# A change to a kernel

A Trainium2 kernel in raw Bass. Each change is traced through the code before it is run; then its result is given, and at the end why.

## The inputs

From the reference program:

~~~python
kernel_name = 'mk_audio_tower_d1_tok_audfeat256_r4_7dd29d'
~~~

The reference program's inputs, by name, type and shape:

~~~text
x: float32 [16, 256, 64]
L0_tok_w: float32 [5, 1, 64]
L0_tok_b: float32 [64]
L0_tok_gamma: float32 [64]
L0_tok_beta: float32 [64]
L0_tok_alpha: float32 [64]
L0_attn_wqv_w: float32 [1536, 64]
L0_attn_wqv_b: float32 [1536]
L0_attn_wk: float32 [8, 64]
L0_attn_fanin_w: float32 [64, 64]
L0_attn_fanin_b: float32 [64]
L0_ffn_router_w1: float32 [64, 32]
L0_ffn_router_b1: float32 [32]
L0_ffn_router_w2: float32 [32, 6]
L0_ffn_router_b2: float32 [6]
L0_ffn_expert_w1: float32 [6, 64, 64]
L0_ffn_expert_b1: float32 [6, 64]
L0_ffn_expert_w2: float32 [6, 64, 64]
L0_ffn_expert_b2: float32 [6, 64]
L0_ffn_expert_w3: float32 [6, 64, 64]
L0_ffn_expert_b3: float32 [6, 64]
~~~

## The kernel

This version passes the check below. Parts that the changes do not touch are left out, as marked.

~~~python
from contextlib import ExitStack
# ... lines 2 to 7 stand in the diff
NB, T_IN, C = 16, 256, 64
TAPS = 5
T = T_IN // 2
NH = 8
P = 128
BG = 2
NG = NB // BG
GC = BG * T
TQ = 4
# ... lines 17 to 50 stand in the diff
        tmp = sb("tmp", [P, NB, C])
        tmp2 = sb("tmp2", [P, NB, C])
        small = sb("small", [P, 8, NB])
        ones = sb("ones", [P, P])
        XT = sb("XT", [P, NB, T])
        x_now = sb("x_now", [P, BG, T])
        x_next = sb("x_next", [P, BG, T])
        neg_x = sb("neg_x", [P, NB, NJ, TQ])
        neg_xw = sb("neg_xw", [P, NB, NH])
# ... lines 60 to 62 left out
        wk8 = sb("wk8", [P, NH])
# ... lines 64 to 66 left out
        qn = sb("qn", [P, NH, BG, T])
# ... lines 68 to 72 left out
        den1 = sb("den1", [P, NH, BG])
        rden = sb("rden", [P, NH, BG])
        OT = sb("OT", [P, NG, T])
# ... lines 76 to 83 stand in the diff
        ident = cst("ident")
        wq = cst("wq").rearrange("p (m n) -> p m n", m=4)
# ... lines 86 to 107 stand in the diff
        neg_x_ready = sem("neg_x_ready")
        xw_psum, xw_ready = sem("xw_psum"), sem("xw_ready")
        base_ready = sem("base_ready")
        x_copied = sem("x_copied")
        qp_ready = sem("qp_ready")
        q_ready = sem("q_ready")
        vp_ready, v_ready = sem("vp_ready"), sem("v_ready")
        win_ready = sem("win_ready")
        dve_half, act_half = sem("dve_half"), sem("act_half")
        half_free = sem("half_free")
        e_ready = sem("e_ready")
        norm_step = sem("norm_step")
# ... lines 120 to 128 stand in the diff
        h2c_ready = sem("h2c_ready")
        y_psum, result_ready, stored = sem("y_psum"), sem("result_ready"), sem("stored")
# ... lines 131 to 152 stand in the diff
            def step(ins):
                steps[0] += 1
                ins.then_inc(pool_step, 1)
                pool.wait_ge(pool_step, steps[0])
            step(nc.gpsimd.memset(ones[:], 1.0))
            step(nc.gpsimd.memset(hot[:], 0.0))
            pool.wait_ge(wk_ready, 1)
            step(nc.gpsimd.tensor_copy(hot[0:C, :, 30], abs_wk[0:C, :]))
# ... lines 161 to 167 stand in the diff
            def group(G, last):
                pool.wait_ge(vp_ready, G * BG + BG)
                flat = XT[:].rearrange("p b t -> p (b t)")
# ... lines 171 to 175 left out
                with pool.Fori(0, NJ // 2) as J:
                    for half in range(2):
                        pool.wait_ge(half_free, G * NHALF + J * 2 + (half + 1))
                        nc.gpsimd.tensor_copy(window[:, half, :, :],
                                              hot[:, :, bass.ds(J * -4 + (30 - 2 * half), 32)]).then_inc(win_ready, 1)
            pool.wait_ge(xt_ready, 4)
# ... lines 182 to 187 stand in the diff
                :, bass.ds(G * (BG * NJ * TQ) + J * (2 * TQ) + (b * NJ * TQ + half * TQ + g), 1)]
            if engine is nc.scalar:
                return nc.scalar.activation(dst, qn[:, :, b, :], ACT.Relu, bias=minus_x)
            return nc.vector.tensor_scalar(dst, qn[:, :, b, :], minus_x, 0.0, ALU.add, ALU.max)
# ... lines 192 to 198 stand in the diff
            act.wait_ge(act_in, 2)
            nc.scalar.activation(small[:, 2, :], small[:, 1, :], ACT.Sqrt).then_inc(act_out, 1)
            act.wait_ge(act_in, 3)
            nc.scalar.activation(tmp2[:], tmp[:], ACT.Relu).then_inc(act_out, 1)
            act.wait_ge(act_in, 4)
            nc.scalar.activation(tmp2[:], tmp[:], ACT.Square).then_inc(act_out, 1)
# ... lines 205 to 210 left out
            def group(G, last):
# ... lines 212 to 219 left out
                for k in range(BANKS):
                    for hd in range(HEADS_PER_BANK * k, HEADS_PER_BANK * (k + 1)):
                        for b in range(BG):
                            e = nc.scalar.activation(
                                A[:, hd, b, :], R[:, hd, b * T:(b + 1) * T], ACT.Exp, scale=-0.25,
                                bias=neg_xw[:].rearrange("p b h -> p (b h)")[:, bass.ds(G * (BG * NH) + (b * NH + hd), 1)],
                                accum_out=den[:, hd, b:b + 1])
                    e.then_inc(e_ready, 1)
                for k in range(BANKS):
                    act.wait_ge(tp_ready, G * BANKS + (k + 1))
                    nc.scalar.activation(AT[:, 2 * k:2 * k + 2, :, :],
                                         ps[:, 4 + k % 2, :].rearrange("p (h b t) -> p h b t", h=2, b=BG),
                                         ACT.Copy).then_inc(at_ready, 1)
            act.wait_ge(xw_ready, 1)
            nc.scalar.activation(small[:, 7, :], small[:, 5, :], ACT.Exp, scale=0.0)
            act.wait_ge(neg_x_ready, 8)
            with act.Fori(0, NG - 1) as G:
# ... lines 237 to 275 stand in the diff
            def step(ins):
                steps[0] += 1
                ins.then_inc(dve_step, 1)
                dve.wait_ge(dve_step, steps[0])
            def over_c(ap):
                return ap.unsqueeze(2).to_broadcast([P, NB, C])
            def over_b(ap):
                return ap.unsqueeze(1).to_broadcast([P, NB, C])
            dve.wait_ge(const_loaded, 16)
            step(nc.vector.tensor_scalar(inv_wk[:], cst("wk"), -1.0, None, ALU.mult))
            step(nc.vector.tensor_tensor(abs_wk[:], cst("wk"), inv_wk[:], ALU.max))
            step(nc.vector.tensor_scalar(abs_wk[:], abs_wk[:], TINY, None, ALU.max))
            step(nc.vector.tensor_scalar(sgn_wk[:], cst("wk"), 0.0, 2.0, ALU.is_ge, ALU.mult))
            step(nc.vector.tensor_scalar(sgn_wk[:], sgn_wk[:], -1.0, None, ALU.add))
# ... lines 290 to 311 stand in the diff
                dve.wait_ge(act_out, turn)
                step(nc.vector.reciprocal(small[:, 3, :], small[:, 2, :]))
                step(nc.vector.tensor_tensor(small[:, 3, :], small[:, 3, :], small[:, 1, :], ALU.mult))
# ... lines 315 to 327 stand in the diff
                step(nc.vector.tensor_reduce(small[:, 0, :], source, AX.X, ALU.add))
                step(nc.vector.tensor_scalar(small[:, 4, :], small[:, 0, :], 1.0 / C, None, ALU.mult))
                nc.vector.tensor_tensor(tmp[:], source, over_c(small[:, 4, :]), ALU.subtract).then_inc(act_in, 1)
                dve.wait_ge(act_out, turn)
# ... lines 332 to 350 stand in the diff
                    for bank in range(2):
                        for k in range(2):
                            hd = 4 * bank + 2 * turn + k
                            ins = nc.vector.tensor_scalar(
                                qn[:, hd, :, :],
# ... lines 356 to 370 stand in the diff
                for b in range(BG):
                    dve.wait_ge(vp_ready, G * BG + (BG + b + 1))
                    nc.vector.tensor_tensor(V[:, b, :, :], ps[:, 4 + 2 * b:6 + 2 * b, :],
                                            rw("bv").rearrange("p (d n) -> p d n", d=2), ALU.add).then_inc(v_ready, 1)
                for k in range(BANKS):
# ... lines 376 to 381 left out
                    nc.vector.tensor_tensor(A[:, hs, :, :], A[:, hs, :, :],
                                            rden[:, hs, :].unsqueeze(3).to_broadcast([P, HEADS_PER_BANK, BG, T]),
                                            ALU.mult).then_inc(a_ready, 1)
            def save_o(G):
                dve.wait_ge(o_done, G + 1)
# ... lines 387 to 413 stand in the diff
            step(nc.vector.tensor_tensor(rt[:, 4], ps[:, 6, 0:NB * NE].rearrange("p (b e) -> p b e", e=NE),
# ... lines 415 to 425 stand in the diff
            step(nc.vector.tensor_tensor(rank6[:, 0], other, mine, ALU.is_equal))
            step(nc.vector.tensor_tensor(rank6[:, 0], rank6[:, 0], lower, ALU.mult))
            step(nc.vector.tensor_tensor(rank6[:, 1], other, mine, ALU.is_gt))
# ... lines 429 to 477 stand in the diff
                        for half in range(2):
                            rows = slice(C * half, C * half + C)
                            ins = nc.tensor.matmul(ps[:, 4 + 2 * turn + half, k * GC:(k + 1) * GC],
# ... lines 481 to 489 left out
            def group(G, last):
# ... lines 491 to 527 left out
                for k in range(BANKS):
                    pe.wait_ge(at_ready, G * BANKS + (k + 1))
                    for hd in range(HEADS_PER_BANK * k, HEADS_PER_BANK * (k + 1)):
                        for d in range(2):
                            for b in range(BG):
                                attn = (AT, A)[d]
                                ins = nc.tensor.matmul(ps[C * b:C * b + C, 6, 0:T],
                                                       V[:, b, d, hd * C:(hd + 1) * C], attn[:, hd, b, :],
                                                       start=(hd == 0 and d == 0), stop=(hd == NH - 1 and d == 1),
                                                       skip_group_check=True)
# ... lines 538 to 665 stand in the diff
    arrays = _pack(inputs)
    nc = _bacc.Bacc("TRN2", target_bir_lowering=False, num_devices=1)
# ... lines 668 to 672 left out
~~~

## The check

Each version is built for the chip and then run in the instruction-level simulator with its race detector on. The run must end, and the outputs must be finite and agree with the reference within bounds. A version can fail by a data race, a semaphore race, a deadlock, NaN or inf, wrong values, a read of memory that it has not written, or a refusal by the build. The simulator fills memory that was never written with NaN and refuses most reads of bytes that still belong to an earlier tile.

## Change 1, to the kernel above

~~~diff
--- before.py
+++ after.py
@@ -2,6 +2,7 @@
 import concourse.bass as bass
 from concourse import mybir
 F32 = mybir.dt.float32
+BF16 = mybir.dt.bfloat16
 ALU = mybir.AluOpType
 ACT = mybir.ActivationFunctionType
 AX = mybir.AxisListType
@@ -17,34 +18,45 @@
 NJ = 32 // 2
 HEADS_PER_BANK = 512 // GC
 NE, RH = 6, 32
-NP = NE // 2
 TINY = 1e-30
 CONV_EPS, LN_EPS = 1e-3, 1e-5
-CHUNK_B = 4
+X_ROWS = T_IN + 4
+LOAD_G = 2
+GH = NG // 2
+PARTS = 3
+CK = PARTS * BG * NE
 COLS = {}
-_at = 0
-for _name, _n in [("ident", P), ("wq", 4 * 2 * C), ("wv", NH * C), ("wk", NH), ("bq", NH), ("fan", P),
-                  ("w1", NE * C), ("w2", NP * P), ("w3", NP * C), ("rw1", RH), ("rw2", NE), ("b1", NP),
-                  ("b2", NP), ("rb1", 1), ("b3", C), ("pick", NP * P)]:
-    COLS[_name] = (_at, _at + _n)
-    _at += _n
-NCOLS = _at
+for _names in ([("ident", P), ("conv_w", TAPS), ("wk", NH), ("bq", NH), ("wq", 4 * 2 * C), ("wv", NH * C)],
+               [("fan", P), ("rw1", BG * RH), ("rw2", BG * NE), ("rb1", 1), ("b1", NE), ("b2", NE), ("b3", P),
+                ("w1", NE * P), ("w2", NE * P), ("w3", NE * P), ("pick", NE * P)]):
+    _at = 0
+    for _name, _n in _names:
+        COLS[_name] = (len(_names) > 6, _at, _at + _n)
+        _at += _n
+    if len(_names) > 6:
+        NCOLS2 = _at
+    else:
+        NCOLS = _at
 ROWS = {}
 _at = 0
-for _name, _n in [("conv_w", TAPS * C), ("conv_b", C), ("gamma", C), ("beta", C), ("alpha", C), ("fan_b", C),
+for _name, _n in [("conv_b", 2 * C), ("gamma", C), ("beta", C), ("alpha", C), ("fan_b", C),
                   ("bv", 2 * NH * C), ("rb2", NE), ("lower", NE * NE)]:
     ROWS[_name] = (_at, _at + _n)
     _at += _n
 NROWS = _at
-def build(nc, x_pad, cols, rows, out):
+def build(nc, x_t, cols, cols2, rows, out):
     with ExitStack() as ctx:
         def sb(name, shape):
             return ctx.enter_context(nc.sbuf_tensor(name, shape, F32))
         def sem(name):
             return ctx.enter_context(nc.semaphore(name))
-        const = sb("const", [P, NCOLS])
+        const = [sb("const", [P, NCOLS]), sb("const2", [P, NCOLS2])]
         row = sb("row", [P, NROWS])
-        x5 = sb("x5", [P, NB, TAPS, C])
+        xc = sb("xc", [P, NG, X_ROWS])
+        conv = sb("conv", [P, TAPS, P])
+        pick_b = ctx.enter_context(nc.sbuf_tensor("pick_b", [P, NE * P], BF16))
+        part_b = ctx.enter_context(nc.sbuf_tensor("part_b", [P, NB * NE], BF16))
+        cwT_b = ctx.enter_context(nc.sbuf_tensor("cwT_b", [P, NG, T], BF16))
         h = sb("h", [P, NB, C])
         base = sb("base", [P, NB, C])
         xn2x = sb("xn2x", [P, NB, 2, C])
@@ -76,8 +88,8 @@
         ps = ctx.enter_context(nc.psum_tensor("ps", [P, 8, 512], F32))
         R = ps[:, 0:4, :].rearrange("p k (h n) -> p (k h) n", n=GC)
         def cst(name):
-            a, b = COLS[name]
-            return const[:, a:b]
+            k, a, b = COLS[name]
+            return const[k][:, a:b]
         def rw(name):
             a, b = ROWS[name]
             return row[:, a:b]
@@ -86,22 +98,24 @@
         wv = cst("wv")
         Dt = D[:, 0, :, :].rearrange("p g n -> p (g n)")
         Du = D[:, 1, :, :].rearrange("p g n -> p (g n)")
-        gate = Dt[:, 0:1024]
+        gate = Dt[:, 0:1024].rearrange("p (g t) -> p g t", g=NG)
         yT = Dt[:, 1024:2048].rearrange("p (g t) -> p g t", g=NG)
         X2T = Dt[:, 2048:3072].rearrange("p (g t) -> p g t", g=NG)
-        rhT = Dt[:, 3072:5120].rearrange("p (i g t) -> p i g t", i=2, g=NG)
-        cwT = Dt[:, 5120:7168].rearrange("p (i g t) -> p i g t", i=2, g=NG)
+        rhT = Dt[:, 3072:4096].rearrange("p (g t) -> p g t", g=NG)
+        cwT = Dt[:, 4096:5120].rearrange("p (g t) -> p g t", g=NG)
+        cw = Dt[:, 5120:5120 + NG * CK].rearrange("p (g k n) -> p g k n", g=NG, k=PARTS)
         H1 = Du[:, 0:1024].rearrange("p (k n) -> p k n", k=2)
         H2 = Du[:, 1024:2048].rearrange("p (k n) -> p k n", k=2)
         H2c = Du[:, 2048:3072].rearrange("p (k n) -> p k n", k=2)
         result = Du[:, 3072:4096].rearrange("p (b c) -> p b c", b=NB)
         rt = Du[:, 4096:4096 + 8 * 96].rearrange("p (k b e) -> p k b e", k=8, e=NE)
         rank6 = Du[:, 5120:5120 + 2 * 576].rearrange("p (k b e f) -> p k b e f", k=2, b=NB, e=NE)
-        const_loaded, rows_loaded = sem("const_loaded"), sem("rows_loaded")
-        x_loaded = [sem(f"x_loaded{i}") for i in range(NB // CHUNK_B)]
+        const_loaded, const2_loaded, rows_loaded = sem("const_loaded"), sem("const2_loaded"), sem("rows_loaded")
+        x_loaded = [sem(f"x_loaded{i}") for i in range(NG // LOAD_G)]
         dve_step = sem("dve_step")
         pool_step = sem("pool_step")
         wk_ready = sem("wk_ready")
+        conv_ready, conv_done = sem("conv_ready"), sem("conv_done")
         stat_ready, stat_summed = sem("stat_ready"), sem("stat_summed")
         act_in, act_out = sem("act_in"), sem("act_out")
         xn_ready, xt_psum, xt_ready = sem("xn_ready"), sem("xt_psum"), sem("xt_ready")
@@ -120,9 +134,11 @@
         a_ready = sem("a_ready")
         tp_ready, at_ready = sem("tp_ready"), sem("at_ready")
         o_done, o_saved = sem("o_done"), sem("o_saved")
+        gate_ready, centred, squared = sem("gate_ready"), sem("centred"), sem("squared")
         y_ready, fan_done = sem("y_ready"), sem("fan_done")
         x2_ready, x2t_psum, x2t_ready = sem("x2_ready"), sem("x2t_psum"), sem("x2t_ready")
         rh_psum, rh_ready, logit_psum = sem("rh_psum"), sem("rh_ready"), sem("logit_psum")
+        pick_ready = sem("pick_ready")
         cw_ready, cwt_psum, cwt_ready = sem("cw_ready"), sem("cwt_psum"), sem("cwt_ready")
         h1_psum, h1_ready = sem("h1_psum"), sem("h1_ready")
         h2_psum, h2_ready = sem("h2_psum"), sem("h2_ready")
@@ -131,22 +147,21 @@
         NHALF = 2 * NJ // 2
         BANKS = 4
         ACT_PIECES = ((0, 1), (2, 1), (3, 1))
-        CHUNKS = [(i, g) for g in range(0, NG, CHUNK_B) for i in range(2)]
-        UNITS = [(n, p) for n in range(len(CHUNKS)) for p in range(NP)]
+        UNITS = [(n, e) for n in range(2) for e in range(NE)]
+        def bs(n):
+            return slice(n * NB // 2, (n + 1) * NB // 2)
         block = ctx.enter_context(nc.Block())
         @block.sync
         def _(sp):
-            for k in range(NB // CHUNK_B):
-                b = slice(k * CHUNK_B, (k + 1) * CHUNK_B)
-                for first, n in ((0, 2), (2, 2), (4, 1)):
-                    src = x_pad[b, first:first + T_IN, :].rearrange("b (t r) c -> t b r c", r=2)[:, :, 0:n, :]
-                    sp.dma_start(x5[:, b, first:first + n, :], src).then_inc(x_loaded[k], 16)
-            for n, (i, g) in enumerate(CHUNKS):
+            for k in range(NG // LOAD_G):
+                g = slice(k * LOAD_G, (k + 1) * LOAD_G)
+                sp.dma_start(xc[:, g, :], x_t[:, g, :]).then_inc(x_loaded[k], 16)
+            sp.dma_start(const[1][:], cols2).then_inc(const2_loaded, 16)
+            for n in range(2):
                 sp.wait_ge(result_ready, n + 1)
-                view = out.rearrange("(g i) t c -> i t g c", i=2)[i, :, g:g + CHUNK_B, :]
-                mine = result.rearrange("p (g i) c -> p i g c", i=2)[:, i, g:g + CHUNK_B, :]
-                sp.dma_start(view, mine).then_inc(stored, 16)
-            sp.wait_ge(stored, 16 * len(CHUNKS))
+                b = slice(n * NB // 2, (n + 1) * NB // 2)
+                sp.dma_start(out[b].rearrange("b t c -> t b c"), result[:, b, :]).then_inc(stored, 16)
+            sp.wait_ge(stored, 32)
         @block.gpsimd
         def _(pool):
             steps = [0]
@@ -161,7 +176,7 @@
             step(nc.gpsimd.tensor_copy(hot[C:P, :, 31], abs_wk[C:P, :]))
             step(nc.gpsimd.tensor_scalar(start_w[:], abs_wk[:].unsqueeze(2).to_broadcast([P, NH, P]), -0.25, None,
                                          ALU.mult))
-            pool.wait_ge(xn_ready, 1)
+            pool.wait_ge(xn_ready, 4)
             step(nc.gpsimd.tensor_tensor(base[:], h[:], xn2x[:, :, 0, :], ALU.add))
             nc.gpsimd.tensor_tensor(base[:], base[:], rw("fan_b").unsqueeze(1).to_broadcast([P, NB, C]),
                                     ALU.add).then_inc(base_ready, 1)
@@ -182,6 +197,8 @@
             with pool.Fori(0, NG - 1) as G:
                 group(G, False)
             group(NG - 1, True)
+            pool.wait_ge(const2_loaded, 16)
+            nc.gpsimd.tensor_copy(pick_b[:], cst("pick")).then_inc(pick_ready, 1)
         def relu_piece(engine, G, J, half, g, b):
             dst = D[:, half, g, :].rearrange("p (h b t) -> p h b t", h=NH, b=BG)[:, :, b, :]
             minus_x = neg_x[:].rearrange("p b j g -> p (b j g)")[
@@ -192,7 +209,7 @@
         PIECES = [(g, b) for g in range(TQ) for b in range(BG)]
         @block.scalar
         def _(act):
-            act.dma_start(const[:], cols).then_inc(const_loaded, 16)
+            act.dma_start(const[0][:], cols).then_inc(const_loaded, 16)
             act.dma_start(row[:], rows.partition_broadcast(P)).then_inc(rows_loaded, 16)
             act.wait_ge(act_in, 1)
             nc.scalar.activation(tmp2[:], tmp[:], ACT.Square).then_inc(act_out, 1)
@@ -237,39 +254,47 @@
                 group(G, False)
             group(NG - 1, True)
             act.wait_ge(o_saved, NG)
-            nc.scalar.activation(gate, OT[:].rearrange("p g t -> p (g t)"), ACT.Exp, scale=-1.702).then_inc(act_out, 1)
+            for n in range(2):
+                gs = slice(n * GH, (n + 1) * GH)
+                nc.scalar.activation(gate[:, gs, :], OT[:, gs, :], ACT.Sigmoid, scale=1.702).then_inc(gate_ready, 1)
+            for n in range(2):
+                act.wait_ge(centred, n + 1)
+                nc.scalar.activation(tmp2[:, bs(n), :], tmp[:, bs(n), :], ACT.Square).then_inc(squared, 1)
             act.wait_ge(act_in, 6)
-            nc.scalar.activation(tmp2[:], tmp[:], ACT.Square).then_inc(act_out, 1)
+            nc.scalar.activation(small[:, 2, :], small[:, 1, :], ACT.Sqrt).then_inc(act_out, 1)
+            act.wait_ge(act_in, 6)
+            nc.scalar.activation(small[:, 7, :], small[:, 1, :], ACT.Exp, scale=0.0)
+            for n in range(2):
+                act.wait_ge(x2t_psum, n + 1)
+                nc.scalar.activation(X2T[:, n * GH:(n + 1) * GH, :],
+                                     ps[:, 2 + n, :].rearrange("p (g t) -> p g t", g=GH), ACT.Copy).then_inc(x2t_ready, 1)
+            for n in range(2):
+                act.wait_ge(rh_psum, n + 1)
+                nc.scalar.activation(rhT[0:BG * RH, n * GH:(n + 1) * GH, :],
+                                     ps[0:BG * RH, 4 + n, :].rearrange("p (g t) -> p g t", g=GH),
+                                     ACT.Relu, bias=cst("rb1")[0:BG * RH, :]).then_inc(rh_ready, 1)
             act.wait_ge(act_in, 7)
-            nc.scalar.activation(small[:, 2, :], small[:, 1, :], ACT.Sqrt).then_inc(act_out, 1)
-            for k in range(2):
-                act.wait_ge(x2t_psum, k + 1)
-                nc.scalar.activation(X2T[:, 4 * k:4 * k + 4, :],
-                                     ps[:, k, :].rearrange("p (g t) -> p g t", g=4), ACT.Copy).then_inc(x2t_ready, 1)
-            for n, (i, g) in enumerate(CHUNKS):
-                act.wait_ge(rh_psum, n + 1)
-                nc.scalar.activation(rhT[0:RH, i, g:g + CHUNK_B, :],
-                                     ps[0:RH, 2 + n, :].rearrange("p (g t) -> p g t", g=CHUNK_B),
-                                     ACT.Relu, bias=cst("rb1")[0:RH, :]).then_inc(rh_ready, 1)
+            nc.scalar.activation(rt[:, 1], rt[:, 0], ACT.Exp).then_inc(act_out, 1)
             act.wait_ge(act_in, 8)
-            nc.scalar.activation(rt[:, 1], rt[:, 0], ACT.Exp).then_inc(act_out, 1)
-            act.wait_ge(act_in, 9)
             nc.scalar.activation(rt[:, 3], rt[:, 2], ACT.Exp).then_inc(act_out, 1)
-            for k in range(4):
-                act.wait_ge(cwt_psum, k + 1)
-                nc.scalar.activation(cwT[0:NE, :, :, :].rearrange("p i g t -> p (i g t)")[:, 512 * k:512 * k + 512],
-                                     ps[0:NE, k, :], ACT.Copy).then_inc(cwt_ready, 1)
-            for u, (n, p) in enumerate(UNITS):
+            for u, (n, e) in enumerate(UNITS):
                 act.wait_ge(h1_psum, u + 1)
                 if u >= 2:
                     act.wait_ge(h2_psum, u - 1)
                 nc.scalar.activation(H1[:, u % 2, :], ps[:, u % 2, :], ACT.Relu,
-                                     bias=cst("b1")[:, p:p + 1]).then_inc(h1_ready, 1)
+                                     bias=cst("b1")[:, e:e + 1]).then_inc(h1_ready, 1)
+                if u == 0:
+                    for m in range(2):
+                        gs = slice(m * GH, (m + 1) * GH)
+                        act.wait_ge(cwt_psum, m + 1)
+                        src = ps[0:CK, 6 + m, :].rearrange("p (g t) -> p g t", g=GH)
+                        nc.scalar.activation(cwT_b[0:CK, gs, :], src, ACT.Copy).then_inc(cwt_ready, 1)
+                        nc.scalar.activation(cwT[0:CK, gs, :], src, ACT.Copy).then_inc(cwt_ready, 1)
                 act.wait_ge(h2_psum, u + 1)
                 if u >= 2:
                     act.wait_ge(h2c_ready, u - 1)
                 nc.scalar.activation(H2[:, u % 2, :], ps[:, 2 + u % 2, :], ACT.Relu,
-                                     bias=cst("b2")[:, p:p + 1]).then_inc(h2_ready, 1)
+                                     bias=cst("b2")[:, e:e + 1]).then_inc(h2_ready, 1)
         @block.vector
         def _(dve):
             steps = [0]
@@ -290,22 +315,20 @@
             step(nc.vector.reciprocal(inv_wk[:], abs_wk[:]))
             step(nc.vector.tensor_tensor(inv_wk[:], inv_wk[:], sgn_wk[:], ALU.mult))
             nc.vector.tensor_scalar(wk8[:], abs_wk[:], -0.125, None, ALU.mult).then_inc(wk_ready, 1)
-            dve.wait_ge(rows_loaded, 16)
-            for k in range(NB // CHUNK_B):
-                b = slice(k * CHUNK_B, (k + 1) * CHUNK_B)
-                dve.wait_ge(x_loaded[k], 48)
-                flat = x5[:, b, :, :].rearrange("p b k c -> p b (k c)")
-                step(nc.vector.tensor_tensor(flat, flat, rw("conv_w").unsqueeze(1).to_broadcast([P, CHUNK_B, TAPS * C]),
-                                             ALU.mult))
-                step(nc.vector.tensor_reduce(tmp[:, b, :], x5[:, b, :, :].rearrange("p b k c -> p b c k"),
-                                             AX.X, ALU.add))
-            step(nc.vector.tensor_tensor(tmp[:], tmp[:], over_b(rw("conv_b")), ALU.add))
-            nc.vector.tensor_reduce(small[:, 0, :], tmp[:], AX.X, ALU.add).then_inc(stat_ready, 1)
+            for k in range(TAPS):
+                ins = nc.vector.tensor_scalar(conv[:, k, :], ident, cst("conv_w")[:, k:k + 1], None, ALU.mult)
+            ins.then_inc(conv_ready, 1)
+            y = ps[:, 0:2, :].rearrange("p k n -> p (k n)").rearrange("p (b c) -> p b c", b=NB)
+            for k in range(2):
+                dve.wait_ge(conv_done, k + 1)
+                red = nc.vector.tensor_reduce(small[:, 0, bs(k)], y[:, bs(k), :], AX.X, ALU.add)
+            red.then_inc(stat_ready, 1)
             dve.wait_ge(stat_summed, 1)
-            step(nc.vector.tensor_scalar(small[:, 3, :], ps[:, 0, 0:NB], 1.0 / (T * C), None, ALU.mult))
-            nc.vector.tensor_tensor(tmp[:], tmp[:], over_c(small[:, 3, :]), ALU.subtract).then_inc(act_in, 1)
+            step(nc.vector.tensor_scalar(small[:, 3, :], ps[:, 2, 0:NB], 1.0 / (T * C), None, ALU.mult))
+            nc.vector.tensor_tensor(tmp[:], y, over_c(small[:, 3, :]), ALU.subtract).then_inc(act_in, 1)
             dve.wait_ge(act_out, 1)
             nc.vector.tensor_reduce(small[:, 0, :], tmp2[:], AX.X, ALU.add).then_inc(stat_ready, 1)
+            dve.wait_ge(rows_loaded, 16)
             dve.wait_ge(stat_summed, 2)
             def root(source, scale, eps, turn):
                 nc.vector.tensor_scalar(small[:, 1, :], source, scale, eps, ALU.mult, ALU.add).then_inc(act_in, 1)
@@ -315,13 +338,13 @@
                 step(nc.vector.tensor_tensor(small[:, 3, :], small[:, 3, :], small[:, 2, :], ALU.add))
                 step(nc.vector.tensor_scalar(small[:, 3, :], small[:, 3, :], 0.5, None, ALU.mult))
                 step(nc.vector.reciprocal(small[:, 5, :], small[:, 3, :]))
-            root(ps[:, 0, NB:2 * NB], 1.0 / (T * C), CONV_EPS, 2)
+            root(ps[:, 2, NB:2 * NB], 1.0 / (T * C), CONV_EPS, 2)
             step(nc.vector.tensor_tensor(h[:], over_b(rw("gamma")), over_c(small[:, 5, :]), ALU.mult))
             step(nc.vector.tensor_tensor(tmp[:], tmp[:], h[:], ALU.mult))
-            step(nc.vector.tensor_tensor(tmp[:], tmp[:], over_b(rw("beta")), ALU.add))
-            nc.vector.tensor_scalar(h[:], tmp[:], 0.0, None, ALU.min).then_inc(act_in, 1)
+            nc.vector.tensor_tensor(tmp[:], tmp[:], over_b(rw("beta")), ALU.add).then_inc(act_in, 1)
             dve.wait_ge(act_in, 3)
-            step(nc.vector.tensor_tensor(h[:], h[:], over_b(rw("alpha")), ALU.mult))
+            step(nc.vector.scalar_tensor_tensor(out=h[:], in0=tmp[:], scalar=0.0, in1=over_b(rw("alpha")),
+                                                op0=ALU.min, op1=ALU.mult))
             dve.wait_ge(act_out, 3)
             step(nc.vector.tensor_tensor(h[:], h[:], tmp2[:], ALU.add))
             def layer_norm(source, turn):
@@ -332,19 +355,19 @@
                 step(nc.vector.tensor_reduce(small[:, 0, :], tmp2[:], AX.X, ALU.add))
                 root(small[:, 0, :], 1.0 / C, LN_EPS, turn + 1)
             layer_norm(h[:], 4)
-            nc.vector.tensor_tensor(xn2x[:, :, 0, :], tmp[:], over_c(small[:, 5, :]), ALU.mult)
-            nc.vector.tensor_tensor(xn2x[:, :, 1, :], tmp[:], over_c(small[:, 5, :]), ALU.mult).then_inc(xn_ready, 1)
+            for k in range(4):
+                b = slice(4 * k, 4 * k + 4)
+                for i in range(2):
+                    ins = nc.vector.tensor_tensor(xn2x[:, b, i, :], tmp[:, b, :],
+                                                  small[:, 5, b].unsqueeze(2).to_broadcast([P, 4, C]), ALU.mult)
+                ins.then_inc(xn_ready, 1)
             for k in range(4):
                 dve.wait_ge(xt_ready, k + 1)
                 for parity in range(2):
                     half = slice(C * parity, C * parity + C)
                     src = XT[half, 4 * k:4 * k + 4, :].rearrange("p b (g j i) -> p i b j g", g=TQ, i=2)[:, parity, :, :, :]
-                    for b in range(4):
-                        ins = nc.vector.tensor_scalar(neg_x[half, 4 * k + b, :, :], src[:, b, :, :], -1.0, None,
-                                                      ALU.mult)
-                    ins.then_inc(neg_x_ready, 1)
-            dve.wait_ge(xw_psum, 1)
-            nc.vector.tensor_copy(neg_xw[:], ps[:, 4, 0:NB * NH].rearrange("p (b h) -> p b h", b=NB)).then_inc(xw_ready, 1)
+                    nc.vector.tensor_scalar(neg_x[half, 4 * k:4 * k + 4, :, :], src, -1.0, None,
+                                            ALU.mult).then_inc(neg_x_ready, 1)
             def save_q(G):
                 for turn in range(2):
                     dve.wait_ge(qp_ready, G * 2 + (turn + 1))
@@ -356,15 +379,16 @@
                                 ps[:, 4 + 2 * turn + bank, k * GC:(k + 1) * GC].rearrange("p (b t) -> p b t", b=BG),
                                 cst("bq")[:, hd:hd + 1], inv_wk[:, hd:hd + 1], ALU.add, ALU.mult)
                     ins.then_inc(q_ready, 1)
+            def pieces(G, J):
+                for half in range(2):
+                    dve.wait_ge(half_free, G * NHALF + J * 2 + (half + 1))
+                    for g, b in PIECES:
+                        if (g, b) not in ACT_PIECES:
+                            piece = relu_piece(nc.vector, G, J, half, g, b)
+                    piece.then_inc(dve_half, 1)
             def group(G, last):
-                with dve.Fori(0, NJ // 2) as J:
-                    dve.wait_ge(q_ready, G * 2 + 2)
-                    for half in range(2):
-                        dve.wait_ge(half_free, G * NHALF + J * 2 + (half + 1))
-                        for g, b in PIECES:
-                            if (g, b) not in ACT_PIECES:
-                                piece = relu_piece(nc.vector, G, J, half, g, b)
-                        piece.then_inc(dve_half, 1)
+                with dve.Fori(1, NJ // 2) as J:
+                    pieces(G, J)
                 if not last:
                     dve.wait_ge(act_half, G * NHALF + NHALF)
                     save_q(G + 1)
@@ -387,27 +411,40 @@
                 nc.vector.tensor_copy(OT[:].rearrange("p g t -> p (g t)")[:, bass.ds(G * T, T)],
                                       ps[:, 6, 0:T]).then_inc(o_saved, 1)
             save_q(0)
+            dve.wait_ge(xw_psum, 1)
+            nc.vector.tensor_copy(neg_xw[:], ps[:, 4, 0:NB * NH].rearrange("p (b h) -> p b h", b=NB)).then_inc(xw_ready, 1)
+            dve.wait_ge(q_ready, 2)
+            pieces(0, 0)
             with dve.Fori(0, NG - 1) as G:
                 group(G, False)
+                dve.wait_ge(q_ready, G * 2 + 4)
+                pieces(G + 1, 0)
                 save_o(G)
             group(NG - 1, True)
             save_o(NG - 1)
-            dve.wait_ge(act_out, 6)
-            step(nc.vector.tensor_scalar(gate, gate, 1.0, None, ALU.add))
-            step(nc.vector.reciprocal(gate, gate))
-            nc.vector.tensor_tensor(yT, OT[:], gate.rearrange("p (g t) -> p g t", g=NG), ALU.mult).then_inc(y_ready, 1)
+            for n in range(2):
+                gs = slice(n * GH, (n + 1) * GH)
+                dve.wait_ge(gate_ready, n + 1)
+                nc.vector.tensor_tensor(yT[:, gs, :], OT[:, gs, :], gate[:, gs, :], ALU.mult).then_inc(y_ready, 1)
             dve.wait_ge(base_ready, 1)
-            dve.wait_ge(fan_done, 1)
-            step(nc.vector.tensor_tensor(h[:].rearrange("p b c -> p (b c)").rearrange("p (k n) -> p k n", k=2),
-                                         base[:].rearrange("p b c -> p (b c)").rearrange("p (k n) -> p k n", k=2),
-                                         ps[:, 0:2, :], ALU.add))
+            for n in range(2):
+                dve.wait_ge(fan_done, n + 1)
+                step(nc.vector.tensor_tensor(h[:, bs(n), :], base[:, bs(n), :],
+                                             ps[:, n, :].rearrange("p (b c) -> p b c", b=NB // 2), ALU.add))
             step(nc.vector.tensor_reduce(small[:, 0, :], h[:], AX.X, ALU.add))
             step(nc.vector.tensor_scalar(small[:, 4, :], small[:, 0, :], 1.0 / C, None, ALU.mult))
-            nc.vector.tensor_tensor(tmp[:], h[:], over_c(small[:, 4, :]), ALU.subtract).then_inc(act_in, 1)
-            dve.wait_ge(act_out, 7)
-            step(nc.vector.tensor_reduce(small[:, 0, :], tmp2[:], AX.X, ALU.add))
-            root(small[:, 0, :], 1.0 / C, LN_EPS, 8)
-            nc.vector.tensor_tensor(tmp[:], tmp[:], over_c(small[:, 5, :]), ALU.mult).then_inc(x2_ready, 1)
+            for n in range(2):
+                nc.vector.tensor_tensor(tmp[:, bs(n), :], h[:, bs(n), :],
+                                        small[:, 4, bs(n)].unsqueeze(2).to_broadcast([P, NB // 2, C]),
+                                        ALU.subtract).then_inc(centred, 1)
+            for n in range(2):
+                dve.wait_ge(squared, n + 1)
+                step(nc.vector.tensor_reduce(small[:, 0, bs(n)], tmp2[:, bs(n), :], AX.X, ALU.add))
+            root(small[:, 0, :], 1.0 / C, LN_EPS, 6)
+            for n in range(2):
+                nc.vector.tensor_tensor(tmp[:, bs(n), :], tmp[:, bs(n), :],
+                                        small[:, 5, bs(n)].unsqueeze(2).to_broadcast([P, NB // 2, C]),
+                                        ALU.mult).then_inc(x2_ready, 1)
             def over_e(ap):
                 return ap.unsqueeze(2).to_broadcast([P, NB, NE])
             dve.wait_ge(logit_psum, 1)
@@ -415,11 +452,11 @@
                                          rw("rb2").unsqueeze(1).to_broadcast([P, NB, NE]), ALU.add))
             step(nc.vector.tensor_reduce(small[:, 6, :], rt[:, 4], AX.X, ALU.max))
             nc.vector.tensor_tensor(rt[:, 0], rt[:, 4], over_e(small[:, 6, :]), ALU.subtract).then_inc(act_in, 1)
-            dve.wait_ge(act_out, 9)
+            dve.wait_ge(act_out, 7)
             step(nc.vector.tensor_reduce(small[:, 6, :], rt[:, 1], AX.X, ALU.add))
             step(nc.vector.reciprocal(small[:, 7, :], small[:, 6, :]))
             nc.vector.tensor_tensor(rt[:, 2], rt[:, 1], over_e(small[:, 7, :]), ALU.mult).then_inc(act_in, 1)
-            dve.wait_ge(act_in, 9)
+            dve.wait_ge(act_in, 8)
             mine = rt[:, 2].unsqueeze(3).to_broadcast([P, NB, NE, NE])
             other = rt[:, 2].unsqueeze(2).to_broadcast([P, NB, NE, NE])
             lower = rw("lower").rearrange("p (e f) -> p e f", e=NE).unsqueeze(1).to_broadcast([P, NB, NE, NE])
@@ -429,49 +466,59 @@
             step(nc.vector.tensor_tensor(rank6[:, 0], rank6[:, 0], rank6[:, 1], ALU.add))
             step(nc.vector.tensor_reduce(rt[:, 5], rank6[:, 0], AX.X, ALU.add))
             step(nc.vector.tensor_scalar(rt[:, 6], rt[:, 5], 1.5, None, ALU.is_lt))
-            dve.wait_ge(act_out, 10)
+            dve.wait_ge(act_out, 8)
             step(nc.vector.tensor_tensor(rt[:, 6], rt[:, 6], rt[:, 3], ALU.mult))
             step(nc.vector.tensor_reduce(small[:, 6, :], rt[:, 6], AX.X, ALU.add))
             step(nc.vector.reciprocal(small[:, 7, :], small[:, 6, :]))
-            nc.vector.tensor_tensor(rt[:, 7], rt[:, 6], over_e(small[:, 7, :]), ALU.mult).then_inc(cw_ready, 1)
-            def finish_chunk(n):
-                i, g = CHUNKS[n]
-                dve.wait_ge(y_psum, NP * (n + 1))
-                where = slice(g, g + CHUNK_B)
-                nc.vector.tensor_tensor(
-                    result.rearrange("p (g i) c -> p i g c", i=2)[:, i, where, :],
-                    h[:].rearrange("p (g i) c -> p i g c", i=2)[:, i, where, :],
-                    ps[:, 6 + n % 2, 0:CHUNK_B * C].rearrange("p (g c) -> p g c", g=CHUNK_B),
-                    ALU.add).then_inc(result_ready, 1)
-            for u, (n, p) in enumerate(UNITS):
+            step(nc.vector.tensor_tensor(rt[:, 7], rt[:, 6], over_e(small[:, 7, :]), ALU.mult))
+            pair = rt[:, 7].rearrange("p (g i) e -> p g (i e)", i=BG)
+            part = part_b[:].rearrange("p (g n) -> p g n", g=NG)
+            step(nc.vector.tensor_copy(part, pair))
+            step(nc.vector.tensor_copy(cw[:, :, 0, :], part))
+            step(nc.vector.tensor_tensor(pair, pair, cw[:, :, 0, :], ALU.subtract))
+            step(nc.vector.tensor_copy(part, pair))
+            step(nc.vector.tensor_copy(cw[:, :, 1, :], part))
+            nc.vector.tensor_tensor(cw[:, :, 2, :], pair, cw[:, :, 1, :], ALU.subtract).then_inc(cw_ready, 1)
+            for u, (n, e) in enumerate(UNITS):
                 dve.wait_ge(h2_ready, u + 1)
                 if u >= 2:
                     dve.wait_ge(y_psum, u - 1)
                 nc.vector.tensor_tensor(H2c[:, u % 2, :], H2[:, u % 2, :], ps[:, 4 + u % 2, :],
                                         ALU.mult).then_inc(h2c_ready, 1)
-                if p == 0 and n >= 1:
-                    finish_chunk(n - 1)
-            finish_chunk(len(CHUNKS) - 1)
+                if u in (NE + 1, len(UNITS) - 1):
+                    dve.wait_ge(y_psum, NE * (n + 1) if u > NE + 1 else NE)
+                    done = n if u > NE + 1 else 0
+                    nc.vector.tensor_tensor(result[:, bs(done), :], h[:, bs(done), :],
+                                            ps[:, 6 + done, :].rearrange("p (b c) -> p b c", b=NB // 2),
+                                            ALU.add).then_inc(result_ready, 1)
         @block.tensor
         def _(pe):
             pe.sem_inc(half_free, 2)
             pe.sem_inc(vp_ready, BG)
             pe.wait_ge(pool_step, 1)
+            pe.wait_ge(conv_ready, 1)
+            pe.wait_ge(rows_loaded, 16)
+            for g in range(NG):
+                if g % LOAD_G == 0:
+                    pe.wait_ge(x_loaded[g // LOAD_G], 16)
+                where = ps[:, g // GH, (g % GH) * P:(g % GH + 1) * P]
+                for k in range(TAPS):
+                    nc.tensor.matmul(where, xc[:, g, k:k + T_IN:2], conv[:, k, :],
+                                     start=(k == 0 and g % GH == 0), stop=False, skip_group_check=True)
+                ins = nc.tensor.matmul(where, ones[0:1, :], rw("conv_b")[0:1, :], start=False, stop=True,
+                                       skip_group_check=True)
+                if g % GH == GH - 1:
+                    ins.then_inc(conv_done, 1)
             for k in range(2):
                 pe.wait_ge(stat_ready, k + 1)
-                nc.tensor.matmul(ps[:, 0, k * NB:(k + 1) * NB], ones[:], small[:, 0, :], start=(k == 0), stop=True,
+                nc.tensor.matmul(ps[:, 2, k * NB:(k + 1) * NB], ones[:], small[:, 0, :], start=(k == 0), stop=True,
                                  skip_group_check=True).then_inc(stat_summed, 1)
-            pe.wait_ge(xn_ready, 1)
             for b in range(NB):
+                pe.wait_ge(xn_ready, b // 4 + 1)
                 ins = nc.tensor.transpose(ps[:, b // 4, (b % 4) * T:(b % 4 + 1) * T],
                                           xn2x[:, b, :, :].rearrange("p i c -> p (i c)"), ident)
                 if b % 4 == 3:
                     ins.then_inc(xt_psum, 1)
-            pe.wait_ge(xt_ready, 4)
-            for b in range(NB):
-                ins = nc.tensor.matmul(ps[:, 4, b * NH:(b + 1) * NH], XT[0:C, b, :], wk8[0:C, :],
-                                       start=(b == 0), stop=True, skip_group_check=True)
-            ins.then_inc(xw_psum, 1)
             def project_q(x):
                 for turn in range(2):
                     for k in range(2):
@@ -538,128 +585,135 @@
                 ins.then_inc(o_done, 1)
                 if not last:
                     pe.wait_ge(o_saved, G + 1)
-            pe.wait_ge(xw_ready, 1)
+            pe.wait_ge(xt_ready, 1)
             project_q(XT[:, 0:BG, :])
+            pe.wait_ge(q_ready, 1)
+            pe.wait_ge(xt_ready, 4)
+            for b in range(NB):
+                ins = nc.tensor.matmul(ps[:, 4, b * NH:(b + 1) * NH], XT[0:C, b, :], wk8[0:C, :],
+                                       start=(b == 0), stop=True, skip_group_check=True)
+            ins.then_inc(xw_psum, 1)
             pe.wait_ge(pool_step, 5)
             start_distances(0)
+            pe.wait_ge(xw_ready, 1)
             with pe.Fori(0, NG - 1) as G:
                 group(G, False)
             group(NG - 1, True)
-            pe.wait_ge(y_ready, 1)
+            pe.wait_ge(const2_loaded, 16)
+            for n in range(2):
+                pe.wait_ge(y_ready, n + 1)
+                for g in range(GH):
+                    ins = nc.tensor.matmul(ps[:, n, g * P:(g + 1) * P], yT[:, n * GH + g, :], cst("fan"),
+                                           start=(g == 0), stop=True, skip_group_check=True)
+                ins.then_inc(fan_done, 1)
+            for n in range(2):
+                pe.wait_ge(x2_ready, n + 1)
+                for g in range(GH):
+                    b = BG * (n * GH + g)
+                    ins = nc.tensor.transpose(ps[:, 2 + n, g * P:(g + 1) * P],
+                                              tmp[:, b:b + BG, :].rearrange("p b c -> p (b c)"), ident)
+                ins.then_inc(x2t_psum, 1)
+            for n in range(2):
+                pe.wait_ge(x2t_ready, n + 1)
+                nc.tensor.matmul(ps[0:BG * RH, 4 + n, :], cst("rw1"), X2T[:, n * GH:(n + 1) * GH, :],
+                                 start=True, stop=True).then_inc(rh_psum, 1)
             for g in range(NG):
-                ins = nc.tensor.matmul(ps[:, g // 4, (g % 4) * P:(g % 4 + 1) * P], yT[:, g, :], cst("fan"),
-                                       start=(g % 4 == 0), stop=True, skip_group_check=True)
-            ins.then_inc(fan_done, 1)
-            pe.wait_ge(x2_ready, 1)
-            for g in range(NG):
-                ins = nc.tensor.transpose(ps[:, g // 4, (g % 4) * P:(g % 4 + 1) * P],
-                                          tmp[:, BG * g:BG * g + BG, :].rearrange("p b c -> p (b c)"), ident)
-                if g % 4 == 3:
-                    ins.then_inc(x2t_psum, 1)
-            for n, (i, g) in enumerate(CHUNKS):
-                pe.wait_ge(x2t_ready, g // 4 + 1)
-                half = slice(C * i, C * i + C)
-                nc.tensor.matmul(ps[0:RH, 2 + n, :], cst("rw1")[half, :], X2T[half, g:g + CHUNK_B, :],
-                                 start=True, stop=True).then_inc(rh_psum, 1)
-            for b in range(NB):
-                g, i = b // 2, b % 2
-                pe.wait_ge(rh_ready, (g // 4) * 2 + i + 1)
-                ins = nc.tensor.matmul(ps[:, 6, b * NE:(b + 1) * NE], rhT[0:RH, i, g, :], cst("rw2")[0:RH, :],
-                                       start=(b == 0), stop=True, skip_group_check=True)
+                pe.wait_ge(rh_ready, g // GH + 1)
+                ins = nc.tensor.matmul(ps[:, 6, g * BG * NE:(g + 1) * BG * NE], rhT[0:BG * RH, g, :],
+                                       cst("rw2")[0:BG * RH, :], start=(g == 0), stop=True, skip_group_check=True)
             ins.then_inc(logit_psum, 1)
-            pe.wait_ge(cw_ready, 1)
-            for i in range(2):
-                for g in range(NG):
-                    n = i * NG + g
-                    ins = nc.tensor.transpose(ps[0:NE, n // 4, (n % 4) * T:(n % 4 + 1) * T], rt[:, 7, 2 * g + i, :], ident)
-                    if n % 4 == 3:
-                        ins.then_inc(cwt_psum, 1)
-            pe.wait_ge(cwt_ready, 4)
             def first_layer(u):
-                n, p = UNITS[u]
-                i, g = CHUNKS[n]
-                half = slice(C * i, C * i + C)
+                n, e = UNITS[u]
                 if u >= 2:
                     pe.wait_ge(h1_ready, u - 1)
-                nc.tensor.matmul(ps[:, u % 2, :], cst("w1")[half, p * P:(p + 1) * P], X2T[half, g:g + CHUNK_B, :],
+                nc.tensor.matmul(ps[:, u % 2, :], cst("w1")[:, e * P:(e + 1) * P], X2T[:, n * GH:(n + 1) * GH, :],
                                  start=True, stop=True).then_inc(h1_psum, 1)
             def second_layer(u):
-                n, p = UNITS[u]
-                i, g = CHUNKS[n]
+                n, e = UNITS[u]
                 if u >= 2:
                     pe.wait_ge(h2c_ready, u - 1)
-                nc.tensor.matmul(ps[:, 4 + u % 2, :], cst("pick")[0:NE, p * P:(p + 1) * P],
-                                 cwT[0:NE, i, g:g + CHUNK_B, :], start=True, stop=True)
+                nc.tensor.matmul(ps[:, 4 + u % 2, :], pick_b[0:CK, e * P:(e + 1) * P],
+                                 cwT_b[0:CK, n * GH:(n + 1) * GH, :], start=True, stop=True)
                 pe.wait_ge(h1_ready, u + 1)
-                nc.tensor.matmul(ps[:, 2 + u % 2, :], cst("w2")[:, p * P:(p + 1) * P], H1[:, u % 2, :],
+                nc.tensor.matmul(ps[:, 2 + u % 2, :], cst("w2")[:, e * P:(e + 1) * P], H1[:, u % 2, :],
                                  start=True, stop=True).then_inc(h2_psum, 1)
             def third_layer(u):
-                n, p = UNITS[u]
-                i, g = CHUNKS[n]
-                if p == 0 and n >= 2:
-                    pe.wait_ge(result_ready, n - 1)
-                if p == 0:
-                    for k in range(CHUNK_B):
-                        nc.tensor.matmul(ps[:, 6 + n % 2, k * C:(k + 1) * C], cwT[0:NE, i, g + k, :],
-                                         cst("b3")[0:NE, :], start=(k == 0), stop=False, skip_group_check=True)
+                n, e = UNITS[u]
+                if e == 0:
+                    for g in range(GH):
+                        nc.tensor.matmul(ps[:, 6 + n, g * P:(g + 1) * P], cwT[0:CK, n * GH + g, :],
+                                         cst("b3")[0:CK, :], start=(g == 0), stop=False, skip_group_check=True)
                 pe.wait_ge(h2c_ready, u + 1)
-                for k in range(CHUNK_B):
-                    ins = nc.tensor.matmul(ps[:, 6 + n % 2, k * C:(k + 1) * C], H2c[:, u % 2, k * T:(k + 1) * T],
-                                           cst("w3")[:, p * C:(p + 1) * C], start=False, stop=(p == NP - 1),
+                for g in range(GH):
+                    ins = nc.tensor.matmul(ps[:, 6 + n, g * P:(g + 1) * P], H2c[:, u % 2, g * T:(g + 1) * T],
+                                           cst("w3")[:, e * P:(e + 1) * P], start=False, stop=(e == NE - 1),
                                            skip_group_check=True)
                 ins.then_inc(y_psum, 1)
-            for u in range(len(UNITS) + 2):
+            first_layer(0)
+            first_layer(1)
+            pe.wait_ge(cw_ready, 1)
+            for g in range(NG):
+                ins = nc.tensor.transpose(ps[0:CK, 6 + g // GH, (g % GH) * T:(g % GH + 1) * T],
+                                          cw[:, g, :, :].rearrange("p k n -> p (k n)"), ident)
+                if g % GH == GH - 1:
+                    ins.then_inc(cwt_psum, 1)
+            pe.wait_ge(cwt_ready, 4)
+            pe.wait_ge(pick_ready, 1)
+            for u in range(len(UNITS) + 1):
                 if u < len(UNITS):
-                    first_layer(u)
-                if 1 <= u <= len(UNITS):
-                    second_layer(u - 1)
-                if u >= 2:
-                    third_layer(u - 2)
+                    if u >= 1 and u + 1 < len(UNITS):
+                        first_layer(u + 1)
+                    second_layer(u)
+                if u >= 1:
+                    third_layer(u - 1)
 def _pack(inputs):
     import numpy as np
     g = {k: np.asarray(v) for k, v in inputs.items()}
     dt = g["x"].dtype
-    x_pad = np.zeros((NB, T_IN + 4, C), dt)
-    x_pad[:, 1:T_IN + 1] = g["x"]
+    x_t = np.zeros((BG, C, NG, X_ROWS), dt)
+    x_t[:, :, :, 1:T_IN + 1] = g["x"].reshape(NG, BG, T_IN, C).transpose(1, 3, 0, 2)
+    packed = [np.zeros((P, NCOLS), dt), np.zeros((P, NCOLS2), dt)]
+    def put(name, rows, value):
+        k, a, b = COLS[name]
+        packed[k][rows, a:b] = value.reshape(value.shape[0], -1)
+    def put_block(name, rows, n, i, value):
+        k, a, _ = COLS[name]
+        a += BG * value.shape[1] * n + value.shape[1] * i
+        packed[k][rows, a:a + value.shape[1]] = value
     wqv_t = g["L0_attn_wqv_w"].T
-    cols = np.zeros((P, NCOLS), dt)
-    def put(name, rows, value):
-        a, b = COLS[name]
-        cols[rows, a:b] = value.reshape(value.shape[0], -1)
-    put("ident", slice(0, P), np.eye(P, dtype=dt))
     q_t = wqv_t[:, :NH * C].reshape(C, NH, 1, C)
     q_t = np.concatenate([q_t, q_t], axis=2)
     v_t = wqv_t[:, NH * C:]
-    bq = g["L0_attn_wqv_b"][:NH * C].reshape(NH, C).T
-    fan_t = g["L0_attn_fanin_w"].T
-    w1 = g["L0_ffn_expert_w1"].transpose(1, 0, 2)
-    for i in range(2):
+    put("ident", slice(0, P), np.eye(P, dtype=dt))
+    for i in range(BG):
         rows = slice(C * i, C * i + C)
+        put("conv_w", rows, g["L0_tok_w"].reshape(TAPS, C).T)
+        put("wk", rows, g["L0_attn_wk"].T)
+        put("bq", rows, g["L0_attn_wqv_b"][:NH * C].reshape(NH, C).T)
         put("wq", rows, q_t[:, 4 * i:4 * i + 4])
         put("wv", rows, v_t[:, NH * C * i:NH * C * (i + 1)])
-        put("wk", rows, g["L0_attn_wk"].T)
-        put("bq", rows, bq)
-        put("w1", rows, w1)
-        put("rw1", rows, g["L0_ffn_router_w1"])
-        put("w3", rows, g["L0_ffn_expert_w3"][i::2].transpose(1, 0, 2))
-        put("b1", rows, g["L0_ffn_expert_b1"][i::2].T)
-        put("b2", rows, g["L0_ffn_expert_b2"][i::2].T)
-        a = COLS["fan"][0] + C * i
-        cols[rows, a:a + C] = fan_t
-        for p in range(NP):
-            a = COLS["w2"][0] + p * P + C * i
-            cols[rows, a:a + C] = g["L0_ffn_expert_w2"][2 * p + i]
-            a = COLS["pick"][0] + p * P + C * i
-            cols[2 * p + i, a:a + C] = 1
-    put("rw2", slice(0, RH), g["L0_ffn_router_w2"])
-    put("rb1", slice(0, RH), g["L0_ffn_router_b1"].reshape(RH, 1))
-    put("b3", slice(0, NE), g["L0_ffn_expert_b3"])
+        put("b1", rows, g["L0_ffn_expert_b1"].T)
+        put("b2", rows, g["L0_ffn_expert_b2"].T)
+        put("rb1", slice(RH * i, RH * i + RH), g["L0_ffn_router_b1"].reshape(RH, 1))
+        put_block("fan", rows, 0, i, g["L0_attn_fanin_w"].T)
+        put_block("rw1", rows, 0, i, g["L0_ffn_router_w1"])
+        put_block("rw2", slice(RH * i, RH * i + RH), 0, i, g["L0_ffn_router_w2"])
+        for e in range(NE):
+            put_block("w1", rows, e, i, g["L0_ffn_expert_w1"][e])
+            put_block("w2", rows, e, i, g["L0_ffn_expert_w2"][e])
+            put_block("w3", rows, e, i, g["L0_ffn_expert_w3"][e])
+            for part in range(PARTS):
+                one = (part * BG + i) * NE + e
+                put_block("pick", slice(one, one + 1), e, i, np.ones((1, C), dt))
+        for part in range(PARTS):
+            put_block("b3", slice((part * BG + i) * NE, (part * BG + i + 1) * NE), 0, i, g["L0_ffn_expert_b3"])
     lower = np.tril(np.ones((NE, NE), dt), -1)
-    parts = {"conv_w": g["L0_tok_w"], "conv_b": g["L0_tok_b"], "gamma": g["L0_tok_gamma"], "beta": g["L0_tok_beta"],
+    conv_b = g["L0_tok_b"]
+    parts = {"conv_b": np.concatenate([conv_b, conv_b]), "gamma": g["L0_tok_gamma"], "beta": g["L0_tok_beta"],
              "alpha": g["L0_tok_alpha"], "fan_b": g["L0_attn_fanin_b"], "bv": g["L0_attn_wqv_b"][NH * C:],
              "rb2": g["L0_ffn_router_b2"], "lower": lower}
     rows = np.concatenate([parts[name].reshape(-1) for name in ROWS]).reshape(NROWS)
-    return {"x_pad": x_pad, "cols": cols, "rows": rows}
+    return {"x_t": x_t.reshape(P, NG, X_ROWS), "cols": packed[0], "cols2": packed[1], "rows": rows}
 def kernel(**inputs):
     import concourse.bacc as _bacc
     from concourse.bass_utils import run_bass_kernel_spmd as _run
~~~

### Trace

1. Hunks in order.
 - Header: `COLS` split into two buffers, `xc`, `conv` and three BF16 buffers added, `x5` removed.
 - D aliases: `gate`, `rhT`, `cwT`, `cw` recut. New semaphores.
 - SP: four input DMAs, `const[1]`, two output DMAs.
 - Pool: waits `xn_ready` 4; casts `pick_b`.
 - ACT: Sigmoid gate, split squares, dummy Exp, renumbered `act_in`/`act_out`, BF16 and F32 copies of the transposed weights.
 - DVE: conv diagonals, statistics from PSUM, fused PReLU, split `xn2x`, wider `neg_x`, xw copy after `save_q(0)`, J=0 pieces hoisted, split tail, three-part weights.
 - PE: convolution in banks 0-1, statistics in bank 2, xw moved, tail for six experts over two halves.
 - `_pack`: new layouts.

2. Column tables. The first list has 6 names and the second 11, so `len(_names) > 6` gives False and True, valid indices into `const` and `packed`. NCOLS = 128+5+8+8+512+512 = 1173; NCOLS2 = 345+4·768 = 3417. Constants grow 7364 bytes, rows shrink 768, `x5` frees 20480, and new buffers take 8320+2560+1536+192+2048 = 14656. Net growth is 772 bytes. The full total cannot be formed because declarations are left out.

3. Convolution indices. `x_t` holds x at 1..256 of 260. Tap k=4 reads 4,6,...,258, inside 260. With `xc` stationary and `conv[:, k, :]` diagonal, the output is [t, (i c)], at g·128+i·64+c. `y` as (b c) with b=2g+i matches. The old taps read `x_pad[2t+k]`, the same rows.

4. Written bits in banks 0-1. Is the partial sum of g=1 lost? `start=(k == 0 and g % GH == 0)` clears only at g=0 and g=4. The PSUM page of the Trainium skill says later matmuls overwrite where the bit is clear and add where it is set; g=1, k=0 overwrites and k=1..4 and the bias add. The K=1 bias reads `ones`, covered by `pool_step` 1, and row data, covered by `rows_loaded`.

5. Operands and collisions. DVE waits `const_loaded` before `conv`; the last write increments `conv_ready`. DVE reads bank 0 after `conv_done` 1 while PE writes bank 1: different banks. Both reductions precede `stat_ready`; sums go to bank 2. The second sum, `start=False`, lands in cleared columns 16..31. It overwrites `small[:, 0]` only after `stat_summed` 1. `y` is last read before `xn_ready`, so transposes may reuse banks 0-3.

6. PReLU. `tmp` goes out with `act_in` 3, and DVE itself waits 3 before `min(tmp,0)*alpha`; Relu arrives in `tmp2` by `act_out` 3. The old h is consumed by a stepped operation first. Closed.

7. `xn_ready` rises to 4, once per four batches after both copies. PE waits `b // 4 + 1` and Pool waits 4. `neg_x` now takes [64,4,16,4], partition plus three free dims, the same rank as the existing `rank6` operands. It increments 2·4 = 8 times, meeting ACT's `neg_x_ready` 8.

8. xw move. PE projects XT[:, 0:2] after `xt_ready` 1. Does xw overwrite unread q in bank 4? `save_q(0)` turn 0 reads banks 4,5 and increments `q_ready`; `pe.wait_ge(q_ready, 1)` stands before xw. Turn 1 uses 6,7. DVE copies bank 4 only after `xw_psum`, and PE waits `xw_ready` before group 0. `save_q(0)` needs nothing from ACT after XT, so no cycle with ACT's `xw_ready` wait. The body of `start_distances` is left out; `xt_ready` 4 still precedes its call, covering the XT readout of banks 0-3.

9. Hoisted pieces. First: G=0, J=0 waits `half_free` 1 and 2, met by the initial 2. It follows `q_ready` 2, which DVE increments after `neg_x`, so the pointer scalars have landed. Middle: after group 3, `pieces(4, 0)` waits `q_ready` 8 and `half_free` 65, 66, that is 2 plus 63 and 64 releases, the halves already consumed in groups 0..3. Last: G=6 supplies group 7's J=0, and `group(7)` runs J=1..7. `dve_half` totals 16 per group as before. Could this block `save_o(G)`? The new waits need main-loop releases and q from inside the group, not `o_saved`. The PE release lines are left out, though their count is fixed by the unchanged Pool waits.

10. qn overwrite: for ACT's reads, `act_half` G·16+16 precedes `save_q(G + 1)`. The hoist then reads the new qn. D is reused only behind `half_free`, not by bank-6 traffic.

11. Semaphore numbers in the tail. Root turns leave both counters at 5, the hidden ACT turn 5 being unchanged. The second LN root makes 6; logits make `act_in` 7 and Exp `act_out` 7; probabilities 8 and 8. The centring stages moved to `centred` and `squared`. The dummy Exp writes `small[:, 7]` before ACT's `act_out` 7, and DVE's reciprocal there waits 7. Its source `small[:, 1]` is not written again.

12. Tail data. Sigmoid(1.702x) equals 1/(1+exp(-1.702x)). ACT waits `o_saved` 8 before touching D. Fan halves use banks 0,1; x2 transposes 2,3; router 4,5; logits 6 with g·12+i·6+e = b·6+e. `pe.wait_ge(const2_loaded, 16)` precedes all PE uses, and ACT biases follow PE's semaphores. `cw` ends at 5408 of 8192 and does not overlap `cwT`.

13. BF16 split. `cw` parts are hi, mid and remainder; each subtraction follows a stepped copy. Rows part·12+i·6+e match `pick` and `b3` rows (part·BG+i)·NE+e. Both pick operands are BF16 with fp32 PSUM output; summing three parts restores the weight nearly exactly. `pick_ready` and `cwt_ready` 4 cover them.

14. Is there a cycle around the transposes? PE issues first layers 0 and 1, then waits `cw_ready` and `cwt_ready`. ACT finishes both router Exps, H1 of unit 0, then the copies, before needing `h2_psum`. Closed. Bank 6 logits are read before `cw_ready`; its transpose is read before `cwt_ready` 4, ahead of `third_layer(0)`.

15. Units. u=0: second(0). u=1: first(2), second(1), third(0). u=6: first(7), second(6), third(5). u=11: second(11), third(10). u=12: third(11). first(2) waits `h1_ready` 1; second(2) waits `h2c_ready` 1; H2c(2) waits `y_psum` 1, supplied at u=1. Every reused buffer has its u-2 wait. DVE at u=7 finishes half 0 after `y_psum` 6 from bank 6, while PE uses bank 7; at u=11 it waits 12, and third(11) needs only `h2c_ready` 12, already issued. SP stores each half and ends at 32.

16. Packing. Block offsets BG·width·n+width·i agree with slices e·128; zeros elsewhere keep the two batches apart. Doubled `conv_b` covers 128 columns.

17. No fault follows from the printed lines. The riskiest access is xw's write into bank 4 behind `project_q`, closed by `pe.wait_ge(q_ready, 1)`; next is the hoisted D write, closed by `half_free`. The forecast is a pass, with residual risk in the left-out PE bodies.

Verdict before the run: it passes the check (chance of passing: 88 in 100).

### Result

The version passed the check.

## Why change 1 passed

A near version failed with a data race:

~~~text
RaceCondition: Single-core race (core 0)
READ(qn) without proper synchronization with prior op WRITE(qn) which is DVE instruction #60, but this READ is only synchronized with DVE instructions through #59.
Prior Instruction I-699 : DVE TensorScalarPtr wait:S[qp_ready]>=2 out=[dt.float32@qn_set+512:[[2048, 128], [1, 256]]] in=[dt.float32@ps_set+3072:[[4096, 128], [1, 256]], dt.float32@const_set+143:[[1173, 128], [1, 1]], dt.float32@inv_wk_set+2:[[8, 128], [1, 1]]] op0=AluOpType.add reverse0=False op1=AluOpType.mult reverse1=False apply_transpose=False is_tensor_scalar_addr=False is_scalar_tensor_tensor=False is_tensor_tensor_scan=False negate_second_output=False 
[cut]
~~~

From that version to this one:

~~~diff
--- before.py
+++ after.py
@@ -414,4 +414,5 @@
             dve.wait_ge(xw_psum, 1)
             nc.vector.tensor_copy(neg_xw[:], ps[:, 4, 0:NB * NH].rearrange("p (b h) -> p b h", b=NB)).then_inc(xw_ready, 1)
+            dve.wait_ge(q_ready, 2)
             pieces(0, 0)
             with dve.Fori(0, NG - 1) as G:
~~~

The fragile place is the hoisted `pieces(0, 0)`, which reads all heads of `qn` on DVE just after `save_q(0)` wrote them there. `dve.wait_ge(q_ready, 2)` keeps it right: the last write of turn 1 gives the second increment. The near version lacks only that line. Its message names the write at `qn_set+512`, head 2 (512 = 2·256), from `ps_set+3072`, bank 6: the first write of turn 1, #60. The other waits reached only #59. That fits the code: `dve.wait_ge(xw_psum, 1)` rests on PE's `pe.wait_ge(q_ready, 1)`, which covers turn 0 only. The cut message does not name the reader; likely it is a relu piece of `pieces(0, 0)`.

The kernel before the change had `dve.wait_ge(q_ready, G * 2 + 2)` inside the J loop. After it, the first group uses the constant 2 and later ones use `dve.wait_ge(q_ready, G * 2 + 4)` after `save_q(G + 1)`.

The deciding rule comes from the message and from the Trainium skill's VectorE page: program order and the DRAIN do not make a same-engine read after write safe. The near version on a chip: not run.

The trace in hindsight. The forecast was right. Step 9 decided it by placing the first piece behind `q_ready` 2, but it argued from the `neg_x` pointer scalars and never named turn 1's `qn` writes as the hazard.

Step 9 is false in "`pieces(4, 0)` waits `q_ready` 8": at G=3, `G * 2 + 4` is 10. Step 2 is false in "rows shrink 768": 320 + 64 - 128 = 256 floats, 1024 bytes; and in "Net growth is 772 bytes": 7364 - 1024 - 20480 + 14656 = 516.

Left-out lines carried the PE releases in step 9, `start_distances` in step 8 and ACT turn 5 in step 11. The pass settles these doubts, and the space total, for the build and simulator only.

To carry over. When a first loop trip is hoisted and its semaphore wait leaves the loop, check that a wait covering the last producing write stands before each hoisted read, even on the same VectorE queue, and that a wait through another engine does not cover only the first part of those writes.
